# A change to a kernel

A Trainium2 kernel in raw Bass. Each change is traced through the code before it is run; then its result is given, and at the end why.

## The inputs

From the reference program:

~~~python
kernel_name = 'mk_recurrent_d2_jaxref_r4_5c9c62'
~~~

The reference program's inputs, by name, type and shape:

~~~text
L0_attn_x: float32 [8, 512, 256]
L0_attn_W_in: float32 [256, 64]
L0_attn_b_in: float32 [64]
L0_attn_W_gate: float32 [256, 256]
L0_attn_b_gate: float32 [256]
L0_attn_A: float32 [64, 64]
L0_attn_Bm: float32 [64, 64]
L0_attn_C: float32 [256, 64]
L0_attn_D: float32 [256, 64]
L0_attn_W_out: float32 [256, 256]
L0_attn_b_out: float32 [256]
L0_ffn_wf: float32 [256, 256]
L0_ffn_uf: float32 [256, 256]
L0_ffn_bf: float32 [256]
L0_ffn_wi: float32 [256, 256]
L0_ffn_ui: float32 [256, 256]
L0_ffn_bi: float32 [256]
L0_ffn_wc: float32 [256, 256]
L0_ffn_uc: float32 [256, 256]
L0_ffn_bc: float32 [256]
L0_ffn_wo: float32 [256, 256]
L0_ffn_uo: float32 [256, 256]
L0_ffn_bo: float32 [256]
L0_ffn_in_c: float32 [256]
L1_attn_W_key: float32 [256, 256]
L1_attn_W_query: float32 [256, 256]
L1_attn_W_value: float32 [256, 256]
L1_attn_W_proj: float32 [256, 256]
L1_ffn_prototypes: float32 [32, 256]
L1_ffn_B: float32 [32, 16, 256]
L1_ffn_A: float32 [32, 256, 16]
L1_ffn_bias: float32 [32, 256]
L1_ffn_temp: float32 []
~~~

## The kernel

This version passes the check below. Parts that the changes do not touch are left out, as marked.

~~~python
from contextlib import ExitStack
import concourse.bass as bass
from concourse import mybir
F32 = mybir.dt.float32
BF16 = mybir.dt.bfloat16
U32 = mybir.dt.uint32
ALU = mybir.AluOpType
ACT = mybir.ActivationFunctionType
AX = mybir.AxisListType
B, T, D = 8, 512, 256
ST = 64
P = 128
KT = D // P
NT = T // P
H, HD = 16, 16
NP, RANK = 32, 16
NR = NP * RANK
HALF = T // 2
HT = NT // 2
STEPS = T // B // 2
EPS = 1e-5
SPLIT = 3
PAIRS = [(0, 0), (0, 1), (0, 2), (1, 0), (1, 1), (2, 0)]
# ... lines 24 to 29 stand in the diff
PU = P_AT[2]
G = 4
GH = H // G
# ... lines 33 to 36 left out
TQ = 5 * GH // 2
TU = G * TQ
# ... lines 39 to 43 left out
class Count:
    def __init__(self, handle, per, step=1, credit=1):
        self.sem, self.per, self.step, self.credit = handle, per, step, credit
    def at(self, it, n):
        return it * (self.per * self.step) + (n * self.step + self.credit)
def two_layers(nc, a, out):
    ctx = ExitStack()
    with ctx:
        def sb(name, shape, dt=F32):
            return ctx.enter_context(nc.sbuf_tensor(name, shape, dt))
        def sem(name):
            return ctx.enter_context(nc.semaphore(name))
        def count(name, per, credit=1):
            return Count(sem(name), per, credit=credit)
        def dcount(name, per):
            return Count(sem(name), per, step=16, credit=16)
        xt_d = nc.dram_tensor("xt_d", (B, P, KT, T), F32, kind="Internal").ap()
        st_d = nc.dram_tensor("st_d", (B, P, 2 * NT), F32, kind="Internal").ap()
        gt_d = nc.dram_tensor("gt_d", (B, P, KT, T), F32, kind="Internal").ap()
        wx_d = nc.dram_tensor("wx_d", (B, P, NT, D), F32, kind="Internal").ap()
        x1_d = nc.dram_tensor("x1_d", (B, P, NT, D), F32, kind="Internal").ap()
        qk_d = nc.dram_tensor("qk_d", (SPLIT, 2, HD, H, T), BF16, kind="Internal").ap()
        HU = sb("HU", [P, B, T])
        w_cd = sb("w_cd", [P, D])
        w_out = sb("w_out", [P, KT, D])
        w_qk = sb("w_qk", [P, 2, KT, D])
# ... lines 70 to 73 left out
        w_pt = sb("w_pt", [P, KT, NP])
        w_bias = sb("w_bias", [P, D])
        ident = sb("ident", [P, P])
# ... lines 77 to 82 stand in the diff
        iota = sb("iota", [P, NP])
        ones = sb("ones", [P, P])
        p2 = sb("p2", [P, NP])
# ... lines 86 to 90 left out
        Q6 = sb("Q6", [P, H, T], BF16)
        K6 = sb("K6", [P, H, T], BF16)
        XT = sb("XT", [P, KT, T])
        GT = sb("GT", [P, KT, T])
# ... lines 95 to 97 left out
        YS = sb("YS", [P, KT, T])
# ... lines 99 to 101 left out
        QF = sb("QF", [P, 2 * KT, T])
# ... lines 103 to 171 left out
        HMT = part(NR // P, T)
        HM = part(T)
        VA = part(NT, H, 32)
        R1 = YS[:, :, :].rearrange("p a b -> p (a b)").rearrange("p (t o) -> p t o", t=NT)
        bo = OS[:, 0:D]
        HMS = (HM, QF[:, 3, :])
        AO = QF[:, 0:KT, :]
        PS = ctx.enter_context(nc.psum_tensor("PS", [P, 8, 512], F32))
        ld_in = sem("ld_in")
# ... lines 181 to 186 stand in the diff
        carried = sem("carried")
        a_x = [sem(f"a_x{i}") for i in range(B)]
        a_st = sem("a_st")
# ... lines 190 to 199 left out
        b_rs = count("b_rs", 2 * 2)
        b_mr = count("b_mr", 2 * 2)
        b_sc = count("b_sc", 2)
# ... lines 203 to 210 left out
        c_u = [count(f"c_u{n}", 1) for n in range(2)]
# ... lines 212 to 217 left out
        c_hs = [count(f"c_hs{n}", n + 1) for n in range(2)]
# ... lines 219 to 233 left out
        w_p = sem("w_p")
# ... lines 235 to 242 left out
        y_p = count("y_p", 2)
        g_h = count("g_h", 1)
        p_xn = count("p_xn", 1)
        p_hq = count("p_hq", 1)
        g_t = count("g_t", 3)
        p_sg = count("p_sg", 1)
        s_mm = count("s_mm", 2)
        s_v = count("s_v", 2)
        s_p = count("s_p", 2)
        n_st = count("n_st", 2 * NT)
        n_rs = count("n_rs", 2)
        n_mr = count("n_mr", 2)
        n_xn = count("n_xn", NT)
        n_x2 = count("n_x2", NT)
# ... lines 257 to 262 stand in the diff
        q_2 = count("q_2", 2)
        q_st = dcount("q_st", SPLIT)
        x_sv = dcount("x_sv", 1)
        x_ld = dcount("x_ld", 1)
        q_ld = [dcount(f"q_ld{n}", 2 * len(BLOCKS)) for n in range(G)]
# ... lines 268 to 271 left out
        d_p = count("d_p", 1)
        d_e = count("d_e", 1)
        d_m = count("d_m", 2 * NT)
        m_mm = count("m_mm", G * SU)
        m_r = count("m_r", G * SU)
        m_t = count("m_t", G)
        m_a = count("m_a", G)
        m_h = count("m_h", G)
# ... lines 280 to 289 left out
        t_mm = count("t_mm", TU)
        t_e = count("t_e", TU, 2)
# ... lines 292 to 301 left out
        def load_part(queue, g, at, n, c):
            heads = slice(g * GH, (g + 1) * GH)
            first = PAIRS[at][0]
# ... lines 305 to 334 left out
        def _(sp):
            for s in (*b_x, *b_sx, *c_x, c_gs, c_ws, l_xt, l_gt, l_wx, l_x, l_st, q_st, x_sv,
                      x_ld, *q_ld, *m_ld, z_o):
                sp.sem_inc(s.sem, s.credit)
            for n in range(2):
                sp.sem_inc(c_x[n].sem, 16)
            def hold():
                sp.sem_inc(carried, 1)
# ... lines 343 to 422 left out
            def save_x1(b):
                sp.wait_ge(s_p.sem, s_p.at(b, 2))
# ... lines 425 to 434 left out
            def save_operands(b, n):
                if n == 0:
                    sp.wait_ge(q_ld[G - 1].sem, q_ld[G - 1].at(b, 0))
# ... lines 438 to 446 left out
            def load_operands(b, g, after):
                sp.wait_ge(q_st.sem, q_st.at(b, SPLIT))
                hold()
                if after:
                    sp.wait_ge(t_mm.sem, t_mm.at(b - 1, (g + 1) * TQ))
# ... lines 452 to 470 left out
            def stage0(b, more, first=False):
                if not first:
                    load_x1(b - 1, more)
                    load_operands(b, 3, True)
                if more:
                    save_x1(b + 1)
# ... lines 477 to 482 left out
            def stage2(b, more):
                if more:
                    save_operands(b + 1, 1)
                    save_operands(b + 1, 2)
                    load_operands(b + 1, 0, True)
                    load_operands(b + 1, 1, True)
            def stage3(b, more):
                if more:
                    load_operands(b + 1, 2, True)
# ... lines 492 to 513 left out
            for g in range(2, G):
                load_operands(0, g, False)
            stage0(0, True, first=True)
            with sp.Fori(0, B - 2) as b:
                stage1(b, True, True)
                stage2(b, True)
                stage3(b, True)
                stage0(b + 1, True)
            stage1(B - 2, True, False)
            stage2(B - 2, True)
            stage3(B - 2, True)
            stage0(B - 1, False)
            stage1(B - 1, False, False)
            stage2(B - 1, False)
            load_x1(B - 1, False)
            sp.wait_ge(z_o.sem, 16 * (B + 1))
# ... lines 530 to 540 stand in the diff
            g_.memset(minus[:, :], -1.0).then_inc(const, 1)
            g_.memset(half1[:, :], 0.5).then_inc(const, 1)
# ... lines 543 to 557 stand in the diff
                g_.tensor_tensor(sst[:, i, 1, 0:HT], amv[:, i, :, 0], minus[:, 0:HT], ALU.mult).then_inc(a_mr, 1)
                pool.wait_ge(a_rs, 2 * i + 1)
                g_.tensor_tensor(sst[:, i, 0, 0:HT], sst[:, i, 0, 0:HT], mhalf[:, 0:HT], ALU.pow).then_inc(a_rs, 1)
                pool.wait_ge(a_rs, 2 * i + 2)
                pool.wait_ge(a_mr, 2 * i + 1)
                g_.tensor_tensor(sst[:, i, 1, 0:HT], sst[:, i, 1, 0:HT], sst[:, i, 0, 0:HT], ALU.mult
                                 ).then_inc(a_mr, 1)
            def late_deviations(it, e):
                pool.wait_ge(b_st.sem, b_st.at(it, 2 * HT * (e + 1)))
                g_.tensor_tensor(est[:, e, 0], amv[:, e, :, 1], eps[:, 0:HT], ALU.add).then_inc(b_rs.sem, 1)
                g_.tensor_tensor(est[:, e, 1], amv[:, e, :, 0], minus[:, 0:HT], ALU.mult).then_inc(b_mr.sem, 1)
                pool.wait_ge(b_rs.sem, b_rs.at(it, 2 * e + 1))
                g_.tensor_tensor(est[:, e, 0], est[:, e, 0], mhalf[:, 0:HT], ALU.pow).then_inc(b_rs.sem, 1)
                pool.wait_ge(b_rs.sem, b_rs.at(it, 2 * e + 2))
                pool.wait_ge(b_mr.sem, b_mr.at(it, 2 * e + 1))
                g_.tensor_tensor(est[:, e, 1], est[:, e, 1], est[:, e, 0], ALU.mult).then_inc(b_mr.sem, 1)
                pool.wait_ge(b_mr.sem, b_mr.at(it, 2 * e + 2))
                g_.tensor_copy(sst[:, bass.ds(2 * it + e, 1), :, HT:].rearrange("p o c j -> p (o c) j"), est[:, e]
                               ).then_inc(b_sc.sem, 1)
            def place(half, lo, hi, at, n):
                return half[lo:hi, :, bass.ds(at, n)].rearrange("p b s -> p s b")
            def give_inputs(b, n):
                at = b * (2 * STEPS) + n * STEPS
                pool.wait_ge(c_hs[n].sem, c_hs[n].at(b, 0))
                g_.tensor_copy(HB[ST:P, n * STEPS:(n + 1) * STEPS], place(HU, ST, P, at, STEPS)
                               ).then_inc(c_u[n].sem, 1)
            def keep_states(b, n, last=0):
                at = b * (2 * STEPS) + n * STEPS
                pool.wait_ge(c_u[1 - n].sem, c_u[1 - n].at(b, 1 if n == 0 else 2 - last))
                pool.wait_ge(c_h.sem, c_h.at(b, (n + 1) * STEPS))
                if n == 0:
                    g_.tensor_copy(place(HU, 0, ST, at, STEPS), HB[0:ST, 1:STEPS + 1]
                                   ).then_inc(c_hs[n].sem, 1)
                else:
                    g_.tensor_copy(place(HU, 0, ST, at, STEPS - 1), HB[0:ST, STEPS + 1:2 * STEPS]
                                   ).then_inc(c_hs[n].sem, 1)
                    pool.wait_ge(c_hs[n].sem, c_hs[n].at(b, 1))
                    g_.tensor_copy(place(HU, 0, ST, at + STEPS - 1, 1), HB[0:ST, 0:1]
                                   ).then_inc(c_hs[n].sem, 1)
# ... lines 597 to 600 left out
            with pool.Fori(0, B // 2) as it:
                pool.wait_ge(c_u[1].sem, c_u[1].at(it, 1))
                late_deviations(it, 0)
                pool.wait_ge(b_sc.sem, b_sc.at(it, 1))
                keep_states(it, 0)
                pool.wait_ge(c_hs[0].sem, c_hs[0].at(it, 1))
                late_deviations(it, 1)
                pool.wait_ge(b_sc.sem, b_sc.at(it, 2))
# ... lines 609 to 612 left out
            pool.wait_ge(c_u[1].sem, c_u[1].at(B // 2, 1))
# ... lines 614 to 621 left out
            pool.wait_ge(c_u[1].sem, c_u[1].at(B - 1, 1))
            pool.wait_ge(n_st.sem, n_st.at(0, NT))
            g_.tensor_tensor(rst[:, 0:HT], mv[:, 0:HT, 1], eps[:, 0:HT], ALU.add).then_inc(f_rs, 1)
            g_.tensor_tensor(mrs[:, 0:HT], mv[:, 0:HT, 0], minus[:, 0:HT], ALU.mult).then_inc(f_mr, 1)
# ... lines 626 to 629 left out
            g_.tensor_tensor(mrs[:, 0:HT], mrs[:, 0:HT], rst[:, 0:HT], ALU.mult).then_inc(f_mr, 1)
# ... lines 631 to 633 left out
            def add_final(b):
                pool.wait_ge(l_wx.sem, l_wx.at(b, 1))
                g_.tensor_tensor(WX[:, :, :], WX[:, :, :], UC[:, :, :], ALU.add).then_inc(p_hq.sem, 1)
            def gate_states(b):
                pool.wait_ge(y_v.sem, y_v.at(b, KT))
                pool.wait_ge(g_h.sem, g_h.at(b, 1))
                g_.tensor_tensor(YS[:, :, :], YS[:, :, :], GT[:, :, :], ALU.mult).then_inc(y_p.sem, 1)
                pool.wait_ge(y_p.sem, y_p.at(b, 1))
                g_.tensor_tensor(YS[:, :, :], YS[:, :, :], XT[:, :, :], ALU.add).then_inc(y_p.sem, 1)
            def add_bias(b):
                pool.wait_ge(x_n.sem, x_n.at(b, NT))
                g_.tensor_tensor(XNB[:, :, :], XNB[:, :, :],
                                 bout[:, :].unsqueeze(1).to_broadcast([P, NT, D]), ALU.add
                                 ).then_inc(p_xn.sem, 1)
            def gate_hidden(b):
                pool.wait_ge(g_t.sem, g_t.at(b, 3))
                g_.tensor_tensor(SG[:, :, :], SG[:, :, :], WX[:, :, :], ALU.mult).then_inc(p_sg.sem, 1)
            def residual(b):
                pool.wait_ge(p_sg.sem, p_sg.at(b, 1))
                pool.wait_ge(s_v.sem, s_v.at(b, 2))
                g_.tensor_tensor(S1[:, :, :], S1[:, :, :], SG[:, :, :], ALU.mult).then_inc(s_p.sem, 1)
                pool.wait_ge(s_p.sem, s_p.at(b, 1))
                pool.wait_ge(l_x.sem, l_x.at(b, 1))
                g_.tensor_tensor(X1[:, :, :], X1[:, :, :], S1[:, :, :], ALU.add).then_inc(s_p.sem, 1)
            def deviations(b, start=0):
                of = slice(start, NT)
                pool.wait_ge(n_st.sem, n_st.at(b, 2 * NT))
                g_.tensor_tensor(rst[:, of], mv[:, of, 1], eps[:, of], ALU.add).then_inc(n_rs.sem, 1)
                g_.tensor_tensor(mrs[:, of], mv[:, of, 0], minus[:, of], ALU.mult).then_inc(n_mr.sem, 1)
                pool.wait_ge(n_rs.sem, n_rs.at(b, 1))
                g_.tensor_tensor(rst[:, of], rst[:, of], mhalf[:, of], ALU.pow).then_inc(n_rs.sem, 1)
                pool.wait_ge(n_mr.sem, n_mr.at(b, 1))
                pool.wait_ge(n_rs.sem, n_rs.at(b, 2))
                g_.tensor_tensor(mrs[:, of], mrs[:, of], rst[:, of], ALU.mult).then_inc(n_mr.sem, 1)
            def roots(b):
                pool.wait_ge(d_v.sem, d_v.at(b, 5))
# ... lines 670 to 687 stand in the diff
            pool.wait_ge(c_hs[1].sem, c_hs[1].at(B, 0))
            pool.wait_ge(ld_b, 16 * len(loads_b))
            deviations(0, HT)
            roots(0)
            pool.wait_ge(f_e, 2)
            pool.wait_ge(y_v.sem, y_v.at(1, KT))
            add_final(1)
# ... lines 695 to 701 stand in the diff
                stage3(b, True)
# ... lines 703 to 715 stand in the diff
                        mm = pe.transpose(PS[:, bank, k * HALF + j * P:k * HALF + (j + 1) * P],
                                          rows_of[:, j, k * P:(k + 1) * P], ident[:, :])
                mm.then_inc(done, 1)
            def project_in(bank, turned_rows, done):
                for k in range(KT):
                    mm = pe.matmul(PS[ST:P, bank, 0:HALF], w_in[:, k], turned_rows[:, k], start=(k == 0),
# ... lines 722 to 734 left out
            pe.wait_ge(init, 2)
# ... lines 736 to 744 left out
            def half(b, n, late, it, side={}):
# ... lines 746 to 765 left out
                pe.wait_ge(c_u[n].sem, c_u[n].at(b, 1))
# ... lines 767 to 790 left out
            for n in range(2):
                pe.wait_ge(c_u[n].sem, c_u[n].at(0, 1))
# ... lines 793 to 802 left out
            def prototype_lengths():
                pe.wait_ge(init, 3)
# ... lines 805 to 824 left out
            def early_mix():
                pe.wait_ge(f_p2, 1)
                for n in range(2):
                    pe.wait_ge(c_hs[n].sem, c_hs[n].at(B // 2, 0))
# ... lines 829 to 852 left out
            def early_query():
                pe.wait_ge(w_p, 2)
# ... lines 855 to 861 left out
            pe.wait_ge(c_c.sem, 8 * B + c_c.credit)
            pe.wait_ge(c_t.sem, 16 * B + c_t.credit)
            cell_out(0, range(HT, NT)).then_inc(f_pe, 1)
            pe.wait_ge(q_r.sem, q_r.at(0, 2))
            for n in range(2):
                pe.wait_ge(c_hs[n].sem, c_hs[n].at(B, 0))
# ... lines 868 to 875 left out
            def leave(b, n):
                if n == 0:
                    pe.wait_ge(w_e.sem, w_e.at(b, 0))
                    pe.wait_ge(h_e.sem, h_e.at(b, 0))
                    pe.wait_ge(y_p.sem, y_p.at(b, 2))
# ... lines 881 to 959 left out
            def scores(b, g, u):
                i, h, n = ROWS[u]
# ... lines 962 to 977 stand in the diff
                pe.wait_ge(m_r.sem, m_r.at(b, (g + 1) * SU))
# ... lines 979 to 987 stand in the diff
                pe.wait_ge(t_e.sem, t_e.at(b, g * TQ + k - 1))
                h, bank = g * GH + k // 5 * 2 + k % 5 // 2, 3 + k % 2
                blocks = PS[:, bank, :].rearrange("p (a q) -> p a q", q=P)
                if k % 5 == 4:
                    turned_tile(h - 2, 2, bank, 0, True)
                    turned_tile(h - 1, 2, bank, 2 * P, False)
                    edge = blocks[:, 0:4:2, :]
                elif k % 5 % 2 == 0:
                    turned_tile(h, 0, bank, 0, True)
                    edge = blocks[:, 0:1, :]
                else:
                    turned_tile(h, 1, bank, 0, True)
# ... lines 1000 to 1006 stand in the diff
                pe.wait_ge(o_v.sem, o_v.at(b, g))
                if g == 0:
                    pe.wait_ge(v_e.sem, v_e.at(b, 2))
                for kt in range(NT):
                    for j in range(GH):
                        w = T - kt * P
                        at = P_AT[kt]
                        mm = pe.matmul(PS[32 * j:32 * j + 32, 5, kt * P:T], VA[:, kt, GH * g + j],
                                       PR[:, g % 2, j, at:at + w],
                                       start=(kt == 0), stop=(kt == NT - 1))
# ... lines 1017 to 1022 left out
            def heads_turn(b, more):
                pe.wait_ge(o_v.sem, o_v.at(b, G))
# ... lines 1025 to 1054 left out
            def stage0(b, more, first=False):
                side = {n: [] for n in range(TQ)}
                if first:
                    side[0] = [lambda: low_rank(b, 2, None), lambda: low_rank_turn(b, 1, None)]
                    side[1] = [lambda: low_rank(b, 3, None), lambda: low_rank_turn(b, 2, None)]
                    side[2] = [lambda: low_rank_turn(b, 3, None)]
                    side[3] = [lambda: weights_turn(b)]
                    side[4] = [lambda: leave(b + 1, 0)]
                    side[5] = [lambda: leave(b + 1, 1)]
                else:
                    side[0].append(lambda: values(b - 1, 3))
                    if more:
                        side[1].append(lambda: leave(b + 1, 0))
                        side[2].append(lambda: leave(b + 1, 1))
                    side[2].append(lambda: values_turn(b - 1, 3))
                    side[4].append(lambda: heads_turn(b - 1, more))
                    side[6].append(lambda: project(b - 1, 0))
                    side[7].append(lambda: project(b - 1, 1))
                side[6 if first else 8].append(lambda: value(b, 0, first))
                side[7 if first else 9].append(lambda: value(b, 1, first))
                stage(b, 0, side, (b, 1))
# ... lines 1076 to 1083 left out
            def stage2(b, more):
                side = {0: [lambda: values(b, 1)], 2: [lambda: values_turn(b, 1)]}
                for n in range(8):
                    side.setdefault(1 + n, []).append(lambda n=n: experts(b, n, more))
                stage(b, 2, side, (b, 3))
            def stage3(b, more, more2):
                side = {0: [lambda: values(b, 2)], 2: [lambda: values_turn(b, 2)]}
                if more2:
                    side[1] = [lambda: mix(b + 2, 0, True)]
                    side[2].append(lambda: mix(b + 2, 1, True))
                if more:
                    for j in range(NT):
                        side.setdefault(3 + j, []).insert(0, lambda j=j: low_rank(b + 1, j, more2))
                        side.setdefault(4 + j, []).append(lambda j=j: low_rank_turn(b + 1, j, more2))
                    side[8] = [lambda: weights_turn(b + 1)]
                stage(b, 3, side, (b + 1, 0) if more else None)
            def fill(n):
# ... lines 1101 to 1103 left out
            fill(FILL[0])
            half_leave(7, 1)
            fill(FILL[1])
# ... lines 1107 to 1112 left out
                                      S1[:, j, k * P:(k + 1) * P], ident[:, :])
                mm.then_inc(n_tr.sem, 1)
            pe.wait_ge(n_xt.sem, n_xt.at(0, KT))
# ... lines 1116 to 1122 stand in the diff
            pe.wait_ge(d_v.sem, d_v.at(0, 1))
            for m in range(KT):
                mix(1, m, False)
            fill(FILL[3])
# ... lines 1127 to 1133 left out
            stage0(0, True, first=True)
            with pe.Fori(0, B - 2) as b:
                stage1(b, True)
                stage2(b, True)
                stage3(b, True, True)
                stage0(b + 1, True)
# ... lines 1140 to 1152 left out
        def _(act):
            s_ = nc.scalar
            for s in (b_xt, b_ue, c_h, c_t, g_t, n_x2, n_xt, q_e, q_1, d_e, h_e, e_t, t_e, o_e, r_e, x_n, g_h, m_a, n_xn,
                      w_e):
                act.sem_inc(s.sem, s.credit)
# ... lines 1158 to 1180 left out
            def half(b, n, late, it, side={}):
                for s in range(STEPS):
# ... lines 1183 to 1185 left out
                    if s == 0:
                        act.wait_ge(c_hs[n].sem, c_hs[n].at(b, 0))
# ... lines 1188 to 1216 left out
            def early_gate():
                act.wait_ge(f_t, 1)
                s_.activation(SG[:, 0:HT], WX[:, 0:HT], ACT.Tanh, scale=0.5).then_inc(f_t, 1)
# ... lines 1220 to 1222 left out
            act.wait_ge(c_t.sem, 16 * B + c_t.credit)
            act.sem_inc(f_act, 1)
# ... lines 1225 to 1232 left out
            def hidden(b, n):
                if n == 0:
                    act.wait_ge(p_hq.sem, p_hq.at(b, 1))
                    s_.activation(WX[:, :, :], WX[:, :, :], ACT.Tanh).then_inc(g_t.sem, 1)
                elif n == 1:
                    act.wait_ge(g_t.sem, g_t.at(b, 1))
                    act.wait_ge(s_p.sem, s_p.at(b, 0))
                    act.wait_ge(n_x2.sem, n_x2.at(b, 0))
                    s_.activation(SG[:, :, :], WX[:, :, :], ACT.Tanh, scale=0.5).then_inc(g_t.sem, 1)
# ... lines 1242 to 1249 left out
            def normalise(b, upto):
                act.wait_ge(n_mr.sem, n_mr.at(b, 2))
# ... lines 1252 to 1259 left out
            def maxima_high(b, g):
                act.wait_ge(m_t.sem, m_t.at(b, g + 1))
                s_.copy(nmh[:, g], PS[0:GH * NT, SU % 3, 0:P]).then_inc(m_a.sem, 1)
# ... lines 1263 to 1284 left out
            def middle(b, c):
                act.wait_ge(q_r.sem, q_r.at(b, KT * (c + 1)))
                s_.copy(QB[:, 1, c * KT:(c + 1) * KT], QF[:, c * KT:(c + 1) * KT]).then_inc(q_1.sem, 1)
            def second_odds(b):
                act.wait_ge(d_v.sem, d_v.at(b, 8))
                s_.activation(odds[:, :], odds[:, :], ACT.Exp, scale=ntemp[:, 0:1]).then_inc(d_e.sem, 1)
# ... lines 1291 to 1294 left out
            def expert_gate(b, p):
# ... lines 1296 to 1298 left out
                s_.activation(SG2[:, 2 * p:2 * p + 2], PS[:, 7 - p, :].rearrange("p (j d) -> p j d", d=D),
                              ACT.Tanh, scale=0.5).then_inc(e_t.sem, 1)
            def exp(b, g, k):
                if k == 0:
                    act.wait_ge(o_mm.sem, o_mm.at(b, g - 1))
                act.wait_ge(t_mm.sem, t_mm.at(b, g * TQ + k + 1))
                j, bank = k // 5 * 2 + k % 5 // 2, 3 + k % 2
# ... lines 1306 to 1316 stand in the diff
                s_.copy(OS[:, :], PS[:, 5, :]).then_inc(o_e.sem, 1)
            def take_heads(b, ahead=1):
# ... lines 1319 to 1326 left out
            def run(steps, n):
                for step in steps.get(n, ()):
                    step()
            def stage(b, g, side):
                for k in range(TQ):
                    exp(b, g, k)
                    run(side, k)
            def stage0(b, more, first=False):
                side = {6: [lambda: maxima_high(b, 1)], 7: [lambda: take_maxima(b, 1)]}
                if first:
                    side[0] = [lambda: take_low_rank(b, 1)]
                    side[1] = [lambda: take_low_rank(b, 2)]
                    side[2] = [lambda: take_low_rank(b, 3)]
                    side[3] = [lambda: take_weights(b)]
                else:
                    side[1] = [lambda: take_values(b - 1, 3)]
                    side[4] = [lambda: take_heads(b - 1)]
                stage(b, 0, side)
# ... lines 1345 to 1357 left out
            def stage2(b, more, more2):
                side = {1: [lambda: take_values(b, 1)], 5: [lambda: expert_gate(b, 0)],
                        6: [lambda: maxima_high(b, 3)], 7: [lambda: take_maxima(b, 3)], 8: [],
                        9: [lambda: expert_gate(b, 1)]}
                if more:
                    side[0] = [lambda: square(b + 1, 0)]
                    side[1].append(lambda: square(b + 1, 1))
                    side[8].append(lambda: second_odds(b + 1))
                if more2:
                    side[2] = [lambda: hidden(b + 2, 0)]
                    side[3] = [lambda: hidden(b + 2, 1)]
                    side[8].append(lambda: open_gate(b + 2))
                stage(b, 2, side)
            def stage3(b, more, more2):
                side = {1: [lambda: take_values(b, 2)]}
                if more2:
                    side[0] = [lambda: hidden(b + 2, 2)]
                    side[2] = [lambda: normal_again(b + 2, 0)]
                    side[3] = [lambda: normal_again(b + 2, 1)]
                if more:
                    side[6] = [lambda: maxima_high(b + 1, 0)]
                    side[7] = [lambda: take_maxima(b + 1, 0)]
                    for j in range(NT):
# ... lines 1381 to 1387 stand in the diff
                for j in (2 * n, 2 * n + 1):
                    s_.activation(SG[:, j], S1[:, j], ACT.Square, accum_out=x2[:, j:j + 1]
                                  ).then_inc(n_x2.sem, 1)
            early_square(0)
            act.wait_ge(p_hq.sem, p_hq.at(0, 1))
            s_.activation(WX[:, HT:], WX[:, HT:], ACT.Tanh).then_inc(g_t.sem, 1)
            act.wait_ge(g_t.sem, g_t.at(0, 1))
            for j in range(HT, NT):
                s_.activation(SG[:, j], WX[:, j], ACT.Tanh, scale=0.5).then_inc(g_t.sem, 1)
            act.wait_ge(n_mr.sem, n_mr.at(0, 2))
            s_.activation(S1[:, 2], X1[:, 2], ACT.Identity, scale=rst[:, 2:3], bias=mrs[:, 2:3]
# ... lines 1399 to 1445 left out
        def _(dve):
            v_ = nc.vector
            for s in (b_st, b_xn, c_w, c_c, n_st, q_r, q_2, v_e, d_v, d_m, m_r, m_h, h_v,
                      e_v, o_r, o_v, z_v, y_v, s_v):
                dve.sem_inc(s.sem, s.credit)
# ... lines 1451 to 1453 left out
            v_.memset(w_ab[:, ST:], 0.0).then_inc(init, 1)
            def aggregate(st, b, base, parts, to):
                dve.wait_ge(st.sem, st.at(b, base + NT))
# ... lines 1457 to 1479 left out
            v_.tensor_copy(CT, c0.unsqueeze(2).to_broadcast([P, KT, T])).then_inc(init, 1)
            dve.wait_ge(a_tr, B)
            v_.tensor_tensor(ptsq, w_pt[:, :, :], w_pt[:, :, :], ALU.mult).then_inc(init, 1)
            v_.scalar_tensor_tensor(out=atemp[:, :], in0=ntemp[:, :], scalar=-1.0, in1=ntemp[:, :],
                                    op0=ALU.mult, op1=ALU.max).then_inc(temps, 1)
            dve.wait_ge(temps, 1)
            v_.tensor_scalar(ntemp[:, :], atemp[:, :], 0.1, None, ALU.max).then_inc(init, 1)
            dve.wait_ge(init, 4)
            v_.reciprocal(ntemp[:, :], ntemp[:, :]).then_inc(init, 1)
            dve.wait_ge(init, 5)
            v_.tensor_scalar(ntemp[:, :], ntemp[:, :], -1.0, None, ALU.mult).then_inc(init, 1)
            def normalise_late(it, e):
                dve.wait_ge(b_x[e].sem, b_x[e].at(it, 1))
                dve.wait_ge(b_mr.sem, b_mr.at(it, 2 * e))
# ... lines 1494 to 1499 left out
                dve.wait_ge(b_rs.sem, b_rs.at(it, 2 * (e + 1)))
                dve.wait_ge(b_tr.sem, b_tr.at(it, e - 1))
                for j in range(HT):
                    mm = v_.tensor_scalar(xnp[e][:, j], xin[e][:, j], amv[:, e, j, 0:1],
                                          est[:, e, 0, j:j + 1], ALU.subtract, ALU.mult)
                mm.then_inc(b_xn.sem, 1)
            def half(b, n, late):
                c = CT[:, :, late * HALF:(late + 1) * HALF]
                dve.wait_ge(c_t.sem, c_t.at(b, 8 * n + 6))
                v_.scalar_tensor_tensor(out=c, in0=TG[:, 0], scalar=1.0, in1=c, op0=ALU.add, op1=ALU.mult
                                        ).then_inc(c_c.sem, 1)
                v_.scalar_tensor_tensor(out=CA, in0=TG[:, 1], scalar=1.0, in1=TG[:, 2], op0=ALU.add,
                                        op1=ALU.mult).then_inc(c_c.sem, 1)
# ... lines 1513 to 1515 left out
                v_.tensor_scalar(c, c, 0.5, None, ALU.mult).then_inc(c_c.sem, 1)
                dve.wait_ge(c_z.sem, c_z.at(b, 5 * n + 5))
                dve.wait_ge(c_ws.sem, c_ws.at(b, n))
                v_.tensor_copy(WS, PS[:, 4, :].rearrange("p (j d) -> p j d", d=D)).then_inc(c_w.sem, 1)
            with dve.Fori(0, B // 2) as it:
# ... lines 1521 to 1536 stand in the diff
            dve.wait_ge(l_x.sem, l_x.at(0, 1))
            for j in range(NT):
                v_.tensor_scalar(XNB[:, j], X1[:, j], stb[:, j:j + 1], stb[:, NT + j:NT + j + 1], ALU.mult, ALU.add
                                 ).then_inc(x_n.sem, 1)
            dve.wait_ge(x_n.sem, x_n.at(0, NT))
            v_.tensor_tensor(XNB[:, :, :], XNB[:, :, :], bout[:, :].unsqueeze(1).to_broadcast([P, NT, D]), ALU.add
                             ).then_inc(p_xn.sem, 1)
            half(B - 2, 1, 1)
            def on_tokens(bank):
                return PS[:, bank, :].rearrange("p (j d) -> p j d", d=D)
            def on_channels(bank):
                return PS[:, bank, :].rearrange("p (k t) -> p k t", k=KT)
            def gated_input(n):
# ... lines 1550 to 1555 left out
                v_.tensor_tensor(YS[:, :, to], YS[:, :, to], GT[:, :, to], ALU.mult).then_inc(f_y, 1)
                dve.wait_ge(f_y, 2 * n + 1)
                v_.tensor_tensor(YS[:, :, to], YS[:, :, to], XT[:, :, to], ALU.add).then_inc(y_p.sem, 1)
            def gated_rows(bank, n):
                of = slice(n * HT, (n + 1) * HT)
                dve.wait_ge(p_xn.sem, p_xn.at(0, 1))
                dve.wait_ge(s_mm.sem, s_mm.at(0, n + 1))
                v_.tensor_tensor(S1[:, of], on_tokens(bank), XNB[:, of], ALU.add).then_inc(s_v.sem, 1)
                dve.wait_ge(s_v.sem, s_v.at(0, n + 1))
                v_.scalar_tensor_tensor(out=S1[:, of], in0=S1[:, of], scalar=0.5, in1=SG[:, of], op0=ALU.mult,
                                        op1=ALU.mult).then_inc(f_y, 1)
                dve.wait_ge(f_y, 2 * n + 2)
                v_.tensor_tensor(X1[:, of], X1[:, of], S1[:, of], ALU.add).then_inc(s_p.sem, 1)
                dve.wait_ge(s_p.sem, s_p.at(0, n + 1))
# ... lines 1570 to 1588 left out
            v_.scalar_tensor_tensor(out=SG[:, 0:HT], in0=SG[:, 0:HT], scalar=1.0, in1=WX[:, 0:HT], op0=ALU.add,
                                    op1=ALU.mult).then_inc(f_s, 1)
# ... lines 1591 to 1599 left out
            for c in range(2):
# ... lines 1601 to 1607 left out
                v_.tensor_copy(QB[:, 1, of, 0:HALF], QF[:, of, 0:HALF]).then_inc(f_q, 1)
# ... lines 1609 to 1617 left out
            def left(b, n):
                if n == 0:
                    dve.wait_ge(p_xn.sem, p_xn.at(b, 1))
# ... lines 1621 to 1623 left out
            def gather_statistics(b):
                dve.wait_ge(s_p.sem, s_p.at(b, 2))
# ... lines 1626 to 1629 left out
            def remainder(b, n):
# ... lines 1631 to 1635 left out
                v_.tensor_tensor(QF[:, n], PS[:, 6 + n % 2, :], QB[:, 0, n], ALU.subtract).then_inc(q_r.sem, 1)
# ... lines 1637 to 1746 left out
            def stage0(b, more, first=False):
                if first:
                    side = {2: [lambda: weigh(b, 2)], 4: [lambda: weigh(b, 3)], 8: [lambda: left(b + 1, 0)],
                            10: [lambda: left(b + 1, 1)]}
                else:
                    side = {6: [], 7: [lambda: divide(b - 1, 3)]}
                    if more:
                        side[4] = [lambda: left(b + 1, 0)]
                        side[6] = [lambda: left(b + 1, 1)]
                stage(side, (b, 1))
                if first:
                    for p in range(2):
                        value(b, p)
                    gather_statistics(b + 1)
                    return
                finish(b - 1, 0)
                if more:
                    gather_statistics(b + 1)
                finish(b - 1, 1)
                value(b, 0)
                value(b, 1)
# ... lines 1768 to 1781 left out
            def stage2(b, more):
                side = {6: [lambda: divide(b, 1)]}
                if more:
                    side[10] = [lambda: distance(b + 1)]
                stage(side, (b, 3))
                if more:
                    odds_apart(b + 1)
                gate(b, 0)
                if more:
                    choose(b + 1)
                gate(b, 1)
            def stage3(b, more, more2):
                side = {6: [lambda: divide(b, 2)]}
                if more2:
                    side[4] = [lambda: mixed(b + 2, 0)]
                    side[6].insert(0, lambda: mixed(b + 2, 1))
                if more:
                    side[8] = [lambda: weigh(b + 1, 0)]
                    side[10] = [lambda: weigh(b + 1, 1), lambda: weigh(b + 1, 2)]
                    stage(side, (b + 1, 0))
                    weigh(b + 1, 3)
                else:
                    stage(side, None)
# ... lines 1805 to 1898 left out
~~~

## The check

Each version is built for the chip and then run in the instruction-level simulator with its race detector on. The run must end, and the outputs must be finite and agree with the reference within bounds. A version can fail by a data race, a semaphore race, a deadlock, NaN or inf, wrong values, a read of memory that it has not written, or a refusal by the build. The simulator fills memory that was never written with NaN and refuses most reads of bytes that still belong to an earlier tile.

## Change 1, to the kernel above

~~~diff
--- before.py
+++ after.py
@@ -24,6 +24,11 @@
 BLOCKS = [(0, 3), (3, 2), (5, 1)]
 KS = len(PAIRS) * HD
 KM = KS + 2
+RUN = 3
+EDGE = RUN * (P - KM)
+Q_STEP = [2.0 ** (60 - 52 * i) for i in range(RUN)]
+K_STEP = [2.0 ** (52 * i - 90) for i in range(RUN)]
+K_PAST = 2.0 ** 66
 SCORE_SCALE = float(D) ** -1.0 * float(HD) ** -0.5
 OUT_SCALE = float(D) ** -0.5
 P_AT = {0: 0, 1: 512, 3: 896, 2: 1024}
@@ -77,6 +82,8 @@
         identb = sb("identb", [P, P], BF16)
         negmask = sb("negmask", [P, P], BF16)
         negmask_t = sb("negmask_t", [P, P], BF16)
+        q_steps = sb("q_steps", [P, P], BF16)
+        k_steps = sb("k_steps", [P, P], BF16)
         halves = sb("halves", [P, 2 * NT])
         mhalf = sb("mhalf", [P, NT])
         eps = sb("eps", [P, NT])
@@ -181,6 +188,7 @@
         ld_w = sem("ld_w")
         ld_b = sem("ld_b")
         const = sem("const")
+        steps = sem("steps")
         init = sem("init")
         temps = sem("temps")
         act_init = sem("act_init")
@@ -257,6 +265,8 @@
         n_tr = count("n_tr", KT)
         n_xt = count("n_xt", KT)
         q_mm = count("q_mm", 4)
+        q_z = count("q_z", G, credit=G)
+        q_free = sem("q_free")
         q_e = count("q_e", 4)
         q_r = count("q_r", 4)
         q_1 = count("q_1", 2)
@@ -530,11 +540,13 @@
         @block.gpsimd
         def _(pool):
             g_ = nc.gpsimd
-            for s in (b_rs, b_mr, b_sc, n_mr, y_p, s_p, p_xn, p_hq, p_sg, n_rs, d_p, *c_u, *c_hs):
+            for s in (b_rs, b_mr, b_sc, n_mr, q_z, y_p, s_p, p_xn, p_hq, p_sg, n_rs, d_p, *c_u, *c_hs):
                 pool.sem_inc(s.sem, s.credit)
             g_.memset(ident[:, :], 0.0).then_inc(const, 1)
             g_.memset(negmask[:, :], 0.0).then_inc(const, 1)
             g_.memset(negmask_t[:, :], 0.0).then_inc(const, 1)
+            g_.memset(q_steps[:, :], 0.0).then_inc(const, 1)
+            g_.memset(k_steps[:, :], 0.0).then_inc(const, 1)
             g_.memset(eps[:, :], EPS).then_inc(const, 1)
             g_.memset(halves[:, :], 0.5).then_inc(const, 1)
             g_.memset(mhalf[:, :], -0.5).then_inc(const, 1)
@@ -543,15 +555,28 @@
             g_.memset(ones[:, :], 1.0).then_inc(const, 1)
             g_.iota(iota[:, :], pattern=[[1, NP]], base=0, channel_multiplier=0,
                     allow_small_or_imprecise_dtypes=True).then_inc(const, 1)
-            pool.wait_ge(const, 10)
+            pool.wait_ge(const, 12)
             g_.affine_select(out=ident[:, :], in_=ident[:, :], compare_op=ALU.not_equal, fill=1.0, base=0,
                              pattern=[[-1, P]], channel_multiplier=1).then_inc(const, 1)
             g_.affine_select(out=negmask[:, :], in_=negmask[:, :], compare_op=ALU.is_ge, fill=-BIG, base=0,
                              pattern=[[-1, P]], channel_multiplier=1).then_inc(const, 1)
             g_.affine_select(out=negmask_t[:, :], in_=negmask_t[:, :], compare_op=ALU.is_ge, fill=-BIG, base=0,
                              pattern=[[1, P]], channel_multiplier=-1).then_inc(const, 1)
-            pool.wait_ge(const, 13)
+            pool.wait_ge(const, 15)
             g_.tensor_copy(identb[:, :], ident[:, :]).then_inc(const, 1)
+            for i in range(RUN):
+                if i:
+                    pool.wait_ge(steps, 2 * i)
+                g_.affine_select(out=q_steps[:, :], in_=q_steps[:, :], compare_op=ALU.not_equal, fill=Q_STEP[i],
+                                 base=RUN * KM - i, pattern=[[1, P]], channel_multiplier=-RUN).then_inc(steps, 1)
+                if i == 0:
+                    g_.affine_select(out=k_steps[:, :], in_=k_steps[:, :], compare_op=ALU.is_ge, fill=-K_PAST,
+                                     base=RUN - 1 - RUN * KM, pattern=[[-1, P]], channel_multiplier=RUN
+                                     ).then_inc(steps, 1)
+                else:
+                    g_.affine_select(out=k_steps[:, :], in_=k_steps[:, :], compare_op=ALU.not_equal, fill=-K_STEP[i],
+                                     base=RUN * KM - i, pattern=[[1, P]], channel_multiplier=-RUN
+                                     ).then_inc(steps, 1)
             for i in range(B):
                 pool.wait_ge(a_st, 2 * HT * (i + 1))
                 g_.tensor_tensor(sst[:, i, 0, 0:HT], amv[:, i, :, 1], eps[:, 0:HT], ALU.add).then_inc(a_rs, 1)
@@ -670,18 +695,28 @@
                 g_.tensor_tensor(near[:, :, :].rearrange("p a b -> p (a b)"),
                                  near[:, :, :].rearrange("p a b -> p (a b)"), halves[:, :], ALU.pow
                                  ).then_inc(d_p.sem, 1)
+            def clear_maxima(b, g):
+                pool.wait_ge(t_mm.sem, t_mm.at(b, (g + 1) * TQ))
+                pool.sem_inc(q_free, 1)
+                g_.memset(Q6[KS:KM, g * GH:(g + 1) * GH, :], 0.0).then_inc(q_z.sem, 1)
             def stage1(b, more, more2):
+                if more:
+                    clear_maxima(b, 0)
                 if more2:
                     add_final(b + 2)
             def stage2(b, more):
                 if more:
+                    clear_maxima(b, 1)
                     roots(b + 1)
             def stage3(b, more2):
+                clear_maxima(b, 2)
                 if more2:
                     gate_hidden(b + 2)
                     gate_states(b + 2)
                     add_bias(b + 2)
-            def stage0(b, more):
+            def stage0(b, more, first=False):
+                if not first:
+                    clear_maxima(b - 1, 3)
                 if more:
                     residual(b + 1)
                     deviations(b + 1)
@@ -695,7 +730,7 @@
             gate_hidden(1)
             gate_states(1)
             add_bias(1)
-            stage0(0, True)
+            stage0(0, True, first=True)
             with pool.Fori(0, B - 2) as b:
                 stage1(b, True, True)
                 stage2(b, True)
@@ -703,13 +738,15 @@
                 stage0(b + 1, True)
             stage1(B - 2, True, False)
             stage2(B - 2, True)
+            stage3(B - 2, False)
+            stage0(B - 1, False)
         @block.tensor
         def _(pe):
             for s in (b_tr, b_u, c_mm, c_z, y_mm, s_mm, n_tr, q_mm, v_mm, d_mm, m_mm, m_t, h_mm, h_t, w_t,
                       e_mm, t_mm, o_mm, o_t, r_t, z_mm):
                 pe.sem_inc(s.sem, s.credit)
             pe.wait_ge(ld_in, 16 * len(loads_in))
-            pe.wait_ge(const, 14)
+            pe.wait_ge(const, 16)
             def turn_rows(bank, rows_of, done):
                 for k in range(KT):
                     for j in range(HT):
@@ -962,16 +999,21 @@
                 bank = u % 3
                 if u == 0:
                     pe.wait_ge(q_ld[g].sem, q_ld[g].at(b, 2 * len(BLOCKS)))
+                    pe.wait_ge(q_z.sem, q_z.at(b - 1, g + 1))
                 elif u == 2:
                     pe.wait_ge(m_h.sem, m_h.at(b, g))
                 elif u > 2:
                     pe.wait_ge(m_r.sem, m_r.at(b, g * SU + u - 2))
-                w = (i + 1) * P
+                w = i * P
                 for e in range(n):
-                    mm = pe.matmul(PS[:, bank, e * w:(e + 1) * w], Q6[0:KS, g * GH + h + e, i * P:(i + 1) * P],
-                                   K6[0:KS, g * GH + h + e, 0:w], start=(e == 0), stop=False)
-                mm = pe.matmul(PS[:, bank, 0:n * w].rearrange("p (n w) -> p n w", n=n)[:, :, w - P:],
-                               identb[:, :], negmask[:, :].unsqueeze(1).to_broadcast([P, n, P]),
+                    hd, at = g * GH + h + e, e * (w + P)
+                    if i:
+                        pe.matmul(PS[:, bank, at:at + w], Q6[0:KS, hd, w:w + P], K6[0:KS, hd, 0:w],
+                                  start=(e == 0), stop=False)
+                    pe.matmul(PS[:, bank, at + w:at + w + P], Q6[:, hd, w:w + P], K6[:, hd, w:w + P],
+                              start=(i == e == 0), stop=False)
+                mm = pe.matmul(PS[:, bank, 0:n * (w + P)].rearrange("p (n w) -> p n w", n=n)[:, :, w + EDGE:],
+                               identb[:, :], negmask[:, EDGE:].unsqueeze(1).to_broadcast([P, n, P - EDGE]),
                                start=False, stop=True)
                 mm.then_inc(m_mm.sem, 1)
             def maxima_turn(b, g):
@@ -979,9 +1021,11 @@
                 pe.transpose(PS[0:GH * NT, SU % 3, 0:P], nm[:, g].rearrange("p h i -> p (h i)"), ident[:, :]
                              ).then_inc(m_t.sem, 1)
             def turned_tile(h, kt, bank, at, first):
-                w = T - kt * P
-                pe.matmul(PS[:, bank, at:at + w], K6[0:KM, h, kt * P:(kt + 1) * P],
-                          Q6[0:KM, h, kt * P:T], start=first, stop=False)
+                k, q, w = kt * P, (kt + 1) * P, T - (kt + 1) * P
+                pe.matmul(PS[:, bank, at:at + P], K6[:, h, k:q], Q6[:, h, k:q], start=first, stop=False)
+                if w:
+                    pe.matmul(PS[:, bank, at + P:at + P + w], K6[0:KM, h, k:q], Q6[0:KM, h, q:T],
+                              start=False, stop=False)
             def turned(b, g, k):
                 if k == 0:
                     pe.wait_ge(m_ld[g].sem, m_ld[g].at(b, 2))
@@ -1000,7 +1044,8 @@
                     turned_tile(h, 3, bank, 3 * P, False)
                     edge = blocks[:, 0:4:3, :]
                 n = edge.shape[1]
-                pe.matmul(edge, identb[:, :], negmask_t[:, :].unsqueeze(1).to_broadcast([P, n, P]),
+                pe.matmul(edge[:, :, EDGE:], identb[:, :],
+                          negmask_t[:, EDGE:].unsqueeze(1).to_broadcast([P, n, P - EDGE]),
                           start=False, stop=True).then_inc(t_mm.sem, 1)
             def values(b, g):
                 pe.wait_ge(t_e.sem, t_e.at(b, (g + 1) * TQ))
@@ -1116,7 +1161,7 @@
             half_query_key(6, 0, 1)
             half_query_key(7, 1, 1)
             pe.wait_ge(f_e, 2)
-            pe.wait_ge(init, 8)
+            pe.wait_ge(init, 10)
             distance(0)
             fill(FILL[2])
             pe.wait_ge(q_r.sem, q_r.at(0, 4))
@@ -1306,11 +1351,11 @@
                 if k % 5 == 4:
                     s_.activation(PR[:, g % 2, j - 2:j, PU:PW],
                                   PS[:, bank, :].rearrange("p (a b) -> p a b", a=2),
-                                  ACT.Exp, scale=SCORE_SCALE).then_inc(t_e.sem, 1)
+                                  ACT.Exp).then_inc(t_e.sem, 1)
                 else:
                     at = k % 5 % 2 * T
                     s_.activation(PR[:, g % 2, j, at:at + T], PS[:, bank, :],
-                                  ACT.Exp, scale=SCORE_SCALE).then_inc(t_e.sem, 1)
+                                  ACT.Exp).then_inc(t_e.sem, 1)
             def take_values(b, g):
                 act.wait_ge(o_mm.sem, o_mm.at(b, g + 1))
                 act.wait_ge(o_t.sem, o_t.at(b, g))
@@ -1381,7 +1426,7 @@
                         side.setdefault(4 + j, []).append(lambda j=j: take_low_rank(b + 1, j))
                     side[8] = [lambda: take_weights(b + 1)]
                 stage(b, 3, side)
-            act.wait_ge(init, 8)
+            act.wait_ge(init, 10)
             def early_square(n):
                 act.wait_ge(n_xn.sem, n_xn.at(0, 2 * (n + 1)))
                 act.wait_ge(s_p.sem, s_p.at(0, n + 1))
@@ -1521,16 +1566,23 @@
                 for n in range(2):
                     normalise_late(it, n)
                     half(it, n, 0)
-            v_.memset(K6[KS:P, :, :], 1.0).then_inc(init, 1)
+            dve.wait_ge(steps, 2 * RUN)
+            v_.tensor_copy(K6[KS:P, :, :].rearrange("p h (i k) -> p (h i) k", k=P),
+                           k_steps[KS:P, :].unsqueeze(1).to_broadcast([P - KS, H * NT, P])).then_inc(init, 1)
             v_.memset(wmt[:, :, :], 0.0).then_inc(init, 1)
             with dve.Fori(B // 2, B - 2) as it:
                 for n in range(2):
                     half(it, n, 1)
+            dve.wait_ge(init, 7)
+            v_.memset(K6[KS:KM, :, :], 1.0).then_inc(init, 1)
+            v_.tensor_copy(Q6[KS:P, :, :].rearrange("p h (i q) -> p (h i) q", q=P),
+                           q_steps[KS:P, :].unsqueeze(1).to_broadcast([P - KS, H * NT, P])).then_inc(init, 1)
             half(B - 2, 0, 1)
             dve.wait_ge(ld_b, 16 * len(loads_b))
             for n in range(2):
-                v_.tensor_copy(w_qk[:, n].rearrange("p k (d h) -> p k d h", h=H),
-                               QF[:, n, :].rearrange("p (k h d) -> p k d h", k=KT, h=H)).then_inc(w_p, 1)
+                v_.tensor_scalar(w_qk[:, n].rearrange("p k (d h) -> p k d h", h=H),
+                                 QF[:, n, :].rearrange("p (k h d) -> p k d h", k=KT, h=H), SCORE_SCALE if n == 0 else 1.0,
+                                 None, ALU.mult).then_inc(w_p, 1)
             dve.wait_ge(l_gt.sem, l_gt.at(0, 1))
             v_.tensor_scalar(GT[:, :, :], GT[:, :, :], 0.5, 0.5, ALU.mult, ALU.add).then_inc(g_h.sem, 1)
             dve.wait_ge(l_st.sem, l_st.at(0, 1))
~~~

### Trace

1. The hunks.
- Constants: KS = 96, KM = 98, RUN = 3, EDGE = 3·30 = 90, Q_STEP = 2^60, 2^8, 2^-44, K_STEP = 2^-90, 2^-38, 2^14, K_PAST = 2^66.
- New bf16 tiles `q_steps`, `k_steps` [128,128], 256 B per partition each; semaphores `steps`, `q_z` (per 4, credit 4), `q_free`.
- Pool: credit for `q_z`, two memsets, `const` waits 12 and 15, six `affine_select` on `steps`.
- Pool: `clear_maxima` zeroes `Q6[96:98]` for one group; new tail calls `stage3(B - 2, False)`, `stage0(B - 1, False)`.
- PE: `const` 16; `scores` waits on `q_z`, splits off a 128-row diagonal matmul, masks only columns 90 to 127.
- PE: `turned_tile` and the `negmask_t` matmul split likewise.
- PE and ACT: `init` 8 becomes 10. Exp loses `scale`.
- DVE: fills `K6[96:128]`, `Q6[96:128]` from the step tiles, sets `K6[96:98]` to 1, scales the query weights.

2. `const`. Twelve writes precede the selects: five memsets, eps, halves, mhalf, minus, half1, ones, iota. Three selects give 15, `identb` 16. The waits 12, 15 and 16 match.

3. `steps`. Each trip adds 2, and `pool.wait_ge(steps, 2 * i)` needs all earlier selects. DVE waits for 6. Trip 0 reads tiles whose memsets fall under `const` 12. Closed.

4. Mask values. The passing `negmask` select keeps where p − j ≥ 0 and fills elsewhere. Let r = p − 98.
- `q_steps`: 294 − i + j − 3p = 0 gives j = 3r + i, so column j < 90 holds Q_STEP[i] on row 98 + j//3 alone.
- `k_steps` trip 0 fills −2^66 where 3r + 2 − j < 0, that is j ≥ 3r + 3. Trips 1 and 2 put −K_STEP[i] at j = 3r + i.
- Query 3r, keys 3r+1, 3r+2: −2^22 and −2^74, masked; key 3r: 0.
- Query 3r+1: key 3r+1 gives −2^-30, negligible; key 3r+2 gives −2^22.
- Query 3r+2: −2^-82 and −2^-30, both kept.
- Later keys: −2^126, −2^74, −2^22. All finite, since 2^126 is below the fp32 limit and each query column has one nonzero row.
- Queries 90 to 127 have zero steps. In `scores` their forbidden keys exceed 90 and `negmask[:, EDGE:]` covers them. In `turned` the columns are queries, and `negmask_t[:, EDGE:]` covers 90 to 127.
- In `scores` a query under 90 with a key over 90 receives both −BIG and −2^126, −2^74 or −2^22. BIG is left out; overflow would need BIG above about 2.5e38.

5. Shapes and PSUM bits. `at = e * (w + P)` keeps the old block width (i+1)·128, so the bank use is unchanged. For i = 0, `start=(i == e == 0)` starts at e = 0; for i > 0 the off-diagonal matmul starts at e = 0. The Trainium skill, "PSUM — Partial Sum Buffer", says the first start clears the bank's bits and later matmuls overwrite clear columns. The mask matmul then adds onto written columns: correct. `turned_tile` with kt = 3 has w = 0 and skips its second matmul. The engine operands start at partition 96, a quadrant boundary.

6. `init`. Old order: `w_ab` memset 1, CT 2, ptsq 3, ntemp 4, 5, 6, K6 7, wmt 8. New: the K6 copy and wmt bring 8, the K6 memset and Q6 copy 10. PE and ACT wait for the total, 10.
Does `dve.wait_ge(init, 7)` order the K6 memset after the K6 copy, when wmt could supply the seventh increment? Both increments come from the VectorE queue, which the PSUM page calls strict FIFO. A loop of `half` calls with waits also lies between. Value 7 is therefore the copy. This is a small residual risk, no more.

7. Who writes `Q6[96:98]`? Rows 96 and 97 of `q_steps` would need j = 3(p − 98) + i < 0, so they are zero. The copy gives zero maxima for batch 0. The diagonal score matmul now reads those rows against ones in K6, so they must be zero again for each batch. PE has passed `init` 10 before the first `scores`. The maxima DMA (`m_ld`) is left out; `maxima_turn` and `maxima_high` precede it, and these follow the scores of that group, which follow the clear.

8. `q_z` counts. at(it, n) = 4·it + n + 4. `scores(b, g)` waits for 4(b − 1) + g + 5 = 4b + g + 1.
- b = 0: values 1 to 4, met by the credit 4.
- Clears run (0,0), (0,1), (0,2), (0,3), (1,0) and so on; clear (b,g) brings 4b + g + 5. `scores(1,0)` needs 5, from clear (0,0). `scores(4,2)` needs 19, from clear (3,2).
- Loop b = 0 to 5 clears through (5,3). The tail clears (6,0) to (6,3), total 32. `scores(7,3)` needs 32. Met.
Consecutive increments are all Pool memsets, each separated by a `t_mm` wait. A possible ambiguity: could clear (b,g+1) land before clear (b,g)? They are a full stage apart on one queue and on the same partitions, so this is remote.

9. Clear against readers. TQ = 10, TU = 40. `t_mm.at(b, (g + 1) * TQ)` marks all ten `turned` steps of group g. For k % 5 == 4, h = 4g + 2 or 4g + 4, and h − 2, h − 1 stay within the group. Matmuls complete in program order per the Trainium skill, "TensorE: Matmul & The Clock Gate", so every read of those rows is done. The maxima DMA of (b,g) finished before `turned` passed `m_ld`. The operand reload is partly left out; BLOCKS cover six pairs of 16 rows, 0 to 95, clear of row 96. `q_free` is incremented and never waited on in the printed lines, so it cannot block.

10. Deadlock? In the loop each clear now precedes other Pool work.
- Clear (b,0), then `add_final(b + 2)`: ACT needs it in `hidden(b + 2, 0)`, stage 2, later than stage 0.
- Clear (b,1), then `roots(b + 1)`: needed by `second_odds(b + 1)` at ACT stage 2, k = 8; PE stage 1 does not depend on it.
- Clear (b,2), then `gate_states(b + 2)`: consumed by `leave(b + 2, 0)` in PE's `stage0(b + 1)`.
- Clear (b − 1,3), then `residual(b + 1)`: its input `s_v` comes from stage 0 of b, already later. The DVE user `gather_statistics` follows the `stage` call inside its stage 0.
- `scores(b + 1, 0)` runs in PE stage 3 of b and needs clear (b,0), two stages earlier. `scores(b,1)` in stage 0 needs clear (b − 1,1).
PE `stage1` is left out. No cycle appears in the printed lines.

11. Scale. SCORE_SCALE = 1/256 · 1/4 = 2^-10, an exact power of two. It multiplies `w_qk[:, 0]` only, so scores and maxima both scale and Exp needs none. The product is the same whichever of query or key index 0 is, provided the projections carry no bias; those lines are left out. Masked entries, at most −2^22, give Exp 0.

12. Weighing. No certain fault was found. The riskiest new access is the Pool memset of `Q6[KS:KM]`. It is closed against readers by `pool.wait_ge(t_mm.sem, t_mm.at(b, (g + 1) * TQ))` and against the next scores by the `q_z` wait. Remaining risks are `init` 7, the unseen BIG and 512 extra bytes of SBUF. The version should pass.

Verdict before the run: it passes the check (chance of passing: 77 in 100).

### Result

The version failed with a data race.

~~~text
RaceCondition: Serialization hazard (Pool instruction with Q7 core 6 writing SBUF partitions 96-111 then Pool instruction with Q7 core 0 writing SBUF partitions 96-111): the earlier instruction is Pool instruction #161 and engine Pool is only synchronized with Pool instructions through #160 when the current instruction issues; two Q7 cores both reading, or both writing, the same 16 SBUF partitions at the same time can corrupt data and hang the Pool engine (seen on trn2 hardware). Make the Pool engine wait for the earlier instruction's completion before it issues the current one.
Earlier instruction:
I-1044 :  PL TensorTensor wait:S[n_rs]>=5 out=[dt.float32@mrs_set:[[4, 128], [1, 4]]] in=[dt.float32@mrs_set:[[4, 128], [1, 4]], dt.float32@rst_set:[[4, 128], [1, 4]]] op=AluOpType.mult  update:S[n_mr]++1
Current instruction:
I-1056 :  PL Memset out=[dt.bfloat16@Q6_set+786432:[[8192, 2], [1, 2048]]] mode=Const constant=0  update:S[q_z]++1
~~~

## Trying a fix

The message pairs I-1044, a Pool TensorTensor over all 128 partitions of `mrs` (core 6 writes 96-111; `n_rs` 5 = 1·2 + 2 + 1, so `deviations(1)`), with I-1056, the Memset of `Q6[KS:KM]`. That memset starts at partition 96, so core 0 does the writing there. `stage0(0, True, first=True)` ends in I-1044 and `clear_maxima(0, 0)` follows; its `t_mm` wait does not cover #161. The added memset set it off. The slip recurs in both directions: `add_final`, `roots`, `add_bias` and `deviations` each precede a clear unwaited, and each clear precedes a full-height write unwaited. Pool needs its own completions: `q_z` after every clear, and the last operation's semaphore at each stage's end, inside the branches, so that the tail never waits for skipped work.

~~~diff
--- before.py
+++ after.py
@@ -700,4 +700,5 @@
                 pool.sem_inc(q_free, 1)
                 g_.memset(Q6[KS:KM, g * GH:(g + 1) * GH, :], 0.0).then_inc(q_z.sem, 1)
+                pool.wait_ge(q_z.sem, q_z.at(b, g + 1))
             def stage1(b, more, more2):
                 if more:
@@ -705,8 +706,10 @@
                 if more2:
                     add_final(b + 2)
+                    pool.wait_ge(p_hq.sem, p_hq.at(b + 2, 1))
             def stage2(b, more):
                 if more:
                     clear_maxima(b, 1)
                     roots(b + 1)
+                    pool.wait_ge(d_p.sem, d_p.at(b + 1, 1))
             def stage3(b, more2):
                 clear_maxima(b, 2)
@@ -715,4 +718,5 @@
                     gate_states(b + 2)
                     add_bias(b + 2)
+                    pool.wait_ge(p_xn.sem, p_xn.at(b + 2, 1))
             def stage0(b, more, first=False):
                 if not first:
@@ -721,4 +725,5 @@
                     residual(b + 1)
                     deviations(b + 1)
+                    pool.wait_ge(n_mr.sem, n_mr.at(b + 1, 2))
             pool.wait_ge(c_hs[1].sem, c_hs[1].at(B, 0))
             pool.wait_ge(ld_b, 16 * len(loads_b))
~~~

Every clear now follows a wait for the last Pool write before it, and each later Pool write follows the clear's own `q_z`. Clear (b, g) raises `q_z` to 4b + g + 5, exactly the value waited for. All five waits name increments already issued on Pool, so they add no cross-engine cycle, tile or semaphore. What remains is a fault hidden behind this one, in the masks, the unseen BIG or the left-out stages; a pass is likely. Chance of passing: 82 in 100.

The patched version passed the check.

The pass confirms the cause, and the waits cure the fault; the patched version was not run on a chip, and no hunk was tested alone. "each clear precedes a full-height write" is false: no such write follows the tail's clears (6,2) and (6,3). "already issued on Pool" is false of `p_xn`: VectorE adds batch 0's increment. The declarations of `WX` and `near`, and batch 0's increment of `p_hq`, stand in left-out lines. Overlap between Pool's cores there is given up.

## Why change 1 failed

The rule comes from the message and holds across different tensors: two Q7 cores must not both read, or both write, the same 16 partitions at once. The Trainium skill, "GPSIMD Engine Reference", agrees that consecutive Pool instructions are no barrier between cores. On a chip, whether the two cores meet depends on timing.

Before the change, `add_final` followed `deviations` in the loop, likely also over 128 partitions, so each core kept to its own 16.

The trace in hindsight. Step 12 named the right instruction, "the Pool memset of `Q6[KS:KM]`", but closed it only against TensorE reads and the next scores. Step 10 listed its Pool neighbours, as in "Clear (b,0), then `add_final(b + 2)`", for deadlock alone, and not the instruction before each clear. Step 5 closed the partition question with "start at partition 96, a quadrant boundary". The unchecked assumption: Pool instructions on different tensors need no mutual wait.

The printed code gave a hint. Around `give_inputs`, which writes `HB[ST:P]`, the Pool waits for its own instructions: on `c_hs[n]` before the copy, and `pool.wait_ge(c_u[1].sem, c_u[1].at(it, 1))` before `late_deviations`. The new memset had no such wait on either side.

The counts of steps 2, 4, 8 and 9 hold on recount. The residual risks that step 12 weighed (`init` 7, BIG, 512 bytes) are untouched by the repair, and the patched version passes with them.

To carry over. When a change adds a GpSimd compute instruction, list on every trip the Pool instructions before and after it that no completion wait separates from it. Count the cores from each operand's start partition, and check that no two different cores both read, or both write, the same 16 partitions, even where the tensors differ.
